# A change to a kernel

A Trainium2 kernel in raw Bass for eight cores. Each change is traced through the code before it is run; then its result is given, and at the end why.

## The inputs

From the reference program:

~~~python
kernel_name = 'mk_decoder_postln_d2_seqx_r4_b2f7f0'
~~~

The reference program's inputs, by name, type and shape, before any split over the cores:

~~~text
x: float32 [2, 1024, 256]
ctx_1024: float32 [2, 77, 256]
fside_1x16xSxS2_0: float32 [1, 16, 1024, 77]
mask_Bx1xSxS2_ik1: int32 [2, 1, 1024, 77]
L0_attn_gamma_h: float32 [256]
L0_attn_wq_h: float32 [256, 512]
L0_attn_wkv_h: float32 [256, 1024]
L0_attn_wo_h: float32 [512, 256]
L0_attn_ln_g: float32 [256]
L0_attn_ln_b: float32 [256]
L0_attn_wqkv_l: float32 [256, 1536]
L0_attn_wo_l: float32 [512, 256]
L0_attn_rt_q: float32 [256]
L0_attn_rt_kv: float32 [256]
L0_xattn_Wq: float32 [256, 256]
L0_xattn_bq: float32 [256]
L0_xattn_Wk: float32 [256, 256]
L0_xattn_bk: float32 [256]
L0_xattn_Wv: float32 [256, 256]
L0_xattn_bv: float32 [256]
L0_xattn_Wo: float32 [256, 256]
L0_ffn_fast_b: float32 [16, 16]
L0_ffn_w_fc: float32 [1024, 256]
L0_ffn_w_proj: float32 [256, 1024]
L0_ffn_u: float32 [1024, 16]
L0_ffn_v: float32 [16, 256]
L0_ffn_gate: float32 []
L1_attn_qkv_w: float32 [768, 256]
L1_attn_temperature: float32 [16, 1, 1]
L1_attn_proj_w: float32 [256, 256]
L1_attn_proj_b: float32 [256]
L1_xattn_w_out: float32 [256, 256]
L1_ffn_v_first: float32 [4, 512, 256]
L1_ffn_capital_shares: float32 [3]
L1_ffn_ln1_w: float32 [256]
L1_ffn_ln1_b: float32 [256]
L1_ffn_ln2_w: float32 [256]
L1_ffn_ln2_b: float32 [256]
L1_ffn_Wr: float32 [256, 256]
L1_ffn_Wv: float32 [256, 256]
L1_ffn_Wo: float32 [256, 256]
L1_ffn_Ws: float32 [256, 256]
L1_ffn_K_rwkv: float32 [2, 256, 1024]
L1_ffn_V_rwkv: float32 [2, 1024, 256]
L1_ffn_conf_rwkv: float32 [2, 256]
L1_ffn_W1: float32 [256, 256]
L1_ffn_W2: float32 [256, 256]
L1_ffn_W3: float32 [256, 256]
L1_ffn_conf_trans: float32 [256]
L1_ffn_w_diff: float32 [256]
L1_ffn_W_aff: float32 [256, 3]
L1_ffn_W_bridge: float32 [256, 256]
~~~

## The kernel

This version passes the check below. Parts that the changes do not touch are left out, as marked.

~~~python
from contextlib import ExitStack
import concourse.bass as bass
from concourse import mybir
F32 = mybir.dt.float32
FR = mybir.dt.float32r
BF16 = mybir.dt.bfloat16
I32 = mybir.dt.int32
ALU = mybir.AluOpType
ACT = mybir.ActivationFunctionType
AXX = mybir.AxisListType.X
P = 128
B, N, D = 2, 1024, 256
T = N // P
U = T // 2
DC = D // P
# ... lines 16 to 21 left out
PAD = 64
NP = N + 2 * PAD
# ... lines 24 to 35 left out
ROWS = COMB * DK + 1
# ... lines 37 to 52 left out
        self.name, self.banks, self.full, self.free = name, banks, full, free
    def bank(self, k):
        return self.banks[k % len(self.banks)]
def decoder(nc, a, out):
    ctx = ExitStack()
    with ctx:
        def sb(name, cols, dt=F32, parts=P):
            return ctx.enter_context(nc.sbuf_tensor(name, [parts] + list(cols), dt))
        def sem(name):
            return ctx.enter_context(nc.semaphore(name))
        X = sb("X", [T, D])
        with ExitStack() as space:
            OHT = space.enter_context(nc.sbuf_tensor("OHT", [P, NSEL // P, N], FR))
        XN = sb("XN", [T, D])
        XT = sb("XT", [2, DC, NP], FR)
        XO = sb("XO", [TO, D])
        XOT = sb("XOT", [DC, NO])
        quarter = sb("quarter", [U])
# ... lines 71 to 75 left out
        ctxT = sb("ctxT", [DC, S2])
        ctxV = sb("ctxV", [D], parts=S2)
        ident = sb("ident", [P])
# ... lines 79 to 87 left out
        cols = sb("cols", [32])
# ... lines 89 to 98 left out
        scol = sb("scol", [2, T])
        cnt = sb("cnt", [2, T, 3])
        rank = sb("rank", [2, T])
        ss0 = sb("ss0", [T])
# ... lines 103 to 114 left out
        def overlay(name, off, cols):
            with ExitStack() as space:
                if off:
                    space.enter_context(nc.sbuf_tensor(f"before_{name}", [P, off], F32))
                return space.enter_context(nc.sbuf_tensor(name, [P] + list(cols), FR))
# ... lines 120 to 122 left out
        oTL = XT[:].rearrange("p i c n -> p (i c n)")[:, P:P + PAIRS * N].rearrange("p (m n) -> p m n", m=PAIRS)
# ... lines 124 to 128 left out
        wqkvP = overlay("wqkvP", 7168, [2, DC, 3 * 512])
# ... lines 130 to 146 left out
        wqkv = r(0, DC, 3 * 512)
        E = r(0, 2, H0, KEYS)
        Srow = r(4096, 2, N)
# ... lines 150 to 157 left out
        xT0 = r(17408, DC, N)
        V1 = r(26624, T + 1, 512)
# ... lines 160 to 162 left out
        xs = XN[:]
# ... lines 164 to 171 left out
        xy = r(33792, 2, DC, 256)
# ... lines 173 to 182 left out
        atN = XN[0:S2].rearrange("p t d -> p (t d)")[:, 0:2 * NC].rearrange("p (e n) -> p e n", e=2)
# ... lines 184 to 186 left out
        KT = R[:, 0:8192].bitcast(BF16).rearrange("p (h n) -> p h n", h=H)
        QT = R[:, 8192:8192 + H * NO // 2].bitcast(BF16).rearrange("p (h n) -> p h n", h=H)
# ... lines 189 to 217 left out
        PS = ctx.enter_context(nc.psum_tensor("PS", [P, 8, 512], F32))
        bk = [PS[:, i, :] for i in range(8)]
        def ring(name, banks):
            return Ring(name, banks, sem(f"{name}_full"), sem(f"{name}_free"))
        A = ring("act_bank", [bk[i] for i in (0, 1, 2, 3)])
        V = ring("dve_bank", [bk[i] for i in (4, 5, 6, 7)])
        SR = ring("score_bank", [bk[i] for i in (4, 5, 6, 7)])
        TR = ring("probT_bank", [bk[i] for i in (1, 2)])
        OR = ring("wout_bank", [bk[i] for i in (0, 3)])
        S1 = ring("self_bank", [PS[:, 2 * i:2 * i + 2, :] for i in range(3)])
# ... lines 228 to 234 stand in the diff
        ld_w1 = sem("ld_w1")
        ld_wqkv1 = sem("ld_wqkv1")
        ld_wout = sem("ld_wout")
        ld_w7 = sem("ld_w7")
        ld_exp = sem("ld_exp")
        st_out = sem("st_out")
        xt_ready = sem("xt_ready")
# ... lines 242 to 252 left out
        wqkv_high = sem("wqkv_high")
# ... lines 254 to 267 left out
        ss0_ready = sem("ss0_ready")
# ... lines 269 to 293 left out
        dve_step = sem("dve_step")
        pool_step = sem("pool_step")
        ld_x = [sem(f"ld_x{u}") for u in range(U)]
        ld_bias = [sem("ld_bias0"), sem("ld_bias1")]
        marks = {}
        const_ready = sem("const_ready")
        ld_once = sem("ld_once")
        ld_routes = sem("ld_routes")
# ... lines 302 to 306 left out
        ss_ready = sem("ss_ready")
        block = ctx.enter_context(nc.Block())
        class Eng:
# ... lines 310 to 314 left out
            def steps(self):
                return self.k
            def job(self, q):
                return self.n.get(q.name, 0)
            def bank(self, q):
                return q.bank(self.job(q) - 1)
            def take(self, q):
                self.n[q.name] = self.job(q) + 1
                return self.job(q)
            def claim(self, q):
                self.n[q.name] = self.job(q) + 1
                return self.job(q) > len(q.banks)
            def space(self, q):
                return self.job(q) - len(q.banks)
            def total(self, q, k=None):
                return self.job(q) if k is None else k
# ... lines 331 to 338 left out
        def _(pe):
# ... lines 340 to 343 left out
            def accumulate(dst, pairs, first=True, last=True):
                for i, (lhsT, rhs) in enumerate(pairs):
                    ins = mm(dst, lhsT, rhs, start=(first and i == 0), stop=(last and i == len(pairs) - 1))
# ... lines 347 to 349 left out
            def turn(u, src, q=V):
                xn[0] += 1
                pe.wait_ge(xn_ready, xn[0])
                if g.claim(q):
                    pe.wait_ge(q.free, g.space(q))
                s = g.bank(q)
                for c in range(DC):
                    for j in range(2):
                        ins = pe.transpose(s[:, 256 * c + P * j:256 * c + P * j + P],
                                           src[:, 2 * u + j, P * c:P * c + P], ident[:])
                ins.then_inc(q.full, 1)
                mark("turn", q)
            def await_turned():
                pe.wait_ge(V.free, g.total(V, marks["turn"][-1]))
            def turn_own(src):
# ... lines 365 to 367 left out
                for c in range(DC):
                    for j in range(TO):
                        ins = pe.transpose(s[:, NO * c + P * j:NO * c + P * j + P], src[:, j, P * c:P * c + P], ident[:])
# ... lines 371 to 373 left out
            def xt(i, c, t):
                return XT[:, i, c, PAD + P * t:PAD + P * t + P]
            def xh(i, c, n):
                return XT[:, i, c, PAD + NC * n:PAD + NC * n + NC]
            def project(w, rhs):
                return [pair for c in range(DC) for pair in split3(lambda i: w(i, c), lambda i: rhs(i, c))]
            def mark(name, q):
                marks.setdefault(name, []).append(g.job(q))
            def routes(k):
                for n in range(NH):
                    if g.claim(A):
# ... lines 385 to 410 stand in the diff
                    accumulate(s, project(lambda i, c: wqkvP[:, i, c, P * m:P * m + P], lambda i, c: xh(i, c, n))).then_inc(A.full, 1)
            pe.wait_ge(wqkv_split, 3)
            pe.wait_ge(const_ready, CONSTS)
            for t in range(T + 1):
                if g.claim(V):
                    pe.wait_ge(V.free, g.space(V))
                s = g.bank(V)
                accumulate(s, project(lambda i, c: XT[:, i, c, P * t:P * t + P], lambda i, c: wqkvP[:, i, c, 1024:1536])).then_inc(V.full, 1)
# ... lines 419 to 426 left out
            for t in range(T):
# ... lines 428 to 439 left out
                for h in range(2):
                    ins = pe.transpose(s[:, 256 * h + P * (t % 2):256 * h + P * (t % 2) + P],
                                       OH[:, t % 4, 0, P * h:P * h + P].bitcast(F32), ident[:])
# ... lines 443 to 481 left out
            def probs(k):
# ... lines 483 to 487 left out
                for e in range(2):
                    for c in range(2):
                        ins = pe.transpose(s[:, P * (2 * e + c):P * (2 * e + c) + P],
                                           E[:, i % 2, 2 * p + e, P * c:P * c + P], ident[:])
                ins.then_inc(TR.full, 1)
            def wout(k):
# ... lines 494 to 499 left out
                for e in range(2):
                    h = DH * (2 * p + e)
                    for c in range(2):
                        v = V1[:, i + c, h:h + DH] if i < T else hv[:, c, h:h + DH]
# ... lines 504 to 506 left out
            def project_context():
                pe.wait_ge(SR.free, WP)
                pe.wait_ge(ld_once, 16 * ONCE)
                pe.wait_ge(ld_ctx, 32)
# ... lines 511 to 513 left out
                for m in range(DC):
                    accumulate(s[:, P * m:P * m + S2], [(xw[:, 1, c, P * m:P * m + P], ctxT[:, c]) for c in range(DC)])
                accumulate(s[0:S2, 256:512], [(ctxT[:, c], xw[:, 2, c]) for c in range(DC)]).then_inc(V.full, 1)
# ... lines 517 to 536 left out
            for u in range(U):
# ... lines 538 to 553 left out
                if u == U - 1:
                    turn(0, X)
# ... lines 556 to 558 left out
                for j in range(2):
# ... lines 560 to 563 left out
                    if t == 0:
                        pe.wait_ge(A.free, g.total(A, marks["ho"][0]))
# ... lines 566 to 569 left out
            turn(1, X)
            pe.wait_ge(V.free, g.total(V, marks["lr"][0]))
# ... lines 572 to 583 left out
            for n in range(NH):
                await_turned()
                for m in range(DC):
                    if n == 0 and m == DC - 1:
                        turn(2, X)
                        turn(3, X)
# ... lines 590 to 597 left out
            def silu_scores(k):
# ... lines 599 to 605 left out
                for i, (w, q) in enumerate(((0, qH), (0, qL), (1, qH))):
                    for s, j in zip(banks, heads):
                        rows = slice(32 * (j // 2), 32 * (j // 2) + 32)
# ... lines 609 to 632 left out
            for u in range(U):
                if u == U - 1:
                    turn(0, X)
# ... lines 636 to 642 left out
            turn(1, X)
            pe.wait_ge(ffn_w_ready, 2)
            for n in range(NH):
                await_turned()
                for m in range(HT):
                    if n == 0 and m == 2:
                        turn(2, X)
                        turn(3, X)
# ... lines 651 to 656 left out
            for u in range(U):
                if u == U - 1:
                    turn(0, X)
# ... lines 660 to 667 left out
            for u in range(1, U):
                turn(u, X)
# ... lines 670 to 681 left out
            def project_kv(t):
                pe.wait_ge(V.free, g.total(V, marks["turn"][t // 2 - U]))
# ... lines 684 to 757 left out
            pe.wait_ge(xn_ready, 4 * U + 1)
# ... lines 759 to 769 left out
            def cross_probs(t):
                for i in range(4):
# ... lines 772 to 775 left out
                    for h in range(4):
                        ins = pe.transpose(s[0:S2, P * h:P * h + P], SC[:, t, 4 * i + h], ident[:])
                    ins.then_inc(A.full, 1)
                mark("cp", A)
            def cross_values(t):
                pe.wait_ge(A.free, g.total(A, marks["cp"][t]))
# ... lines 782 to 813 left out
            pe.wait_ge(xn_ready, 4 * U + 3)
            turn_own(XN)
# ... lines 816 to 829 left out
            pe.wait_ge(A.free, g.total(A, marks["st"][0]))
            wide(A, W2, lambda c: ST[:, c])
            mark("ss2", A)
            pe.wait_ge(xn_ready, 4 * U + 4)
            turn_own(XN)
# ... lines 835 to 867 left out
                ins = accumulate(s[:, D * j:D * j + D], [(TT[:, c, P * j:P * j + P], w7[:, W3, c]) for c in range(DC)])
            ins.then_inc(V.full, 1)
            mark("end", V)
            pe.wait_ge(V.free, g.total(V))
            pe.wait_ge(A.free, g.total(A))
        @block.sync
        def _(sp):
# ... lines 875 to 880 stand in the diff
                (tinv[:], a["temp"].partition_broadcast(P)),
                (cap[:], a["capital"].partition_broadcast(P)),
                (quarter[:], a["quarter"].partition_broadcast(P)),
                (gatew[:, :, 0:7], a["gates"].rearrange("(c p) e -> p c e", p=P)),
                (xw[:, 0], a["Wq0"].rearrange("(c p) n -> p c n", p=P)),
                (xw[:, 1], a["Wk0"].rearrange("(c p) n -> p c n", p=P)),
                (xw[:, 2], a["Wv0"].rearrange("(c p) n -> p c n", p=P)),
                (xw[:, 3], a["Wo0"].rearrange("(c p) n -> p c n", p=P)),
            ):
                sp.dma_start(dst, src).then_inc(ld_once, 16)
            sp.wait_ge(pt_used, WP)
            sp.dma_start(W1T, a["w_fcT"].rearrange("(c p) n -> p c n", p=P)).then_inc(ld_fc, 16)
            sp.dma_start(W2T, a["w_projT"].rearrange("(c p) n -> p c n", p=P)).then_inc(ld_proj, 16)
            for dst, src in ((lr_v, a["v"]), (lr_u, a["uT"]), (lr_fb, a["fbT"])):
                sp.dma_start(dst, src).then_inc(ld_low, 16)
            sp.wait_ge(V.full, g.total(V, marks["l0"][0]))
            sp.dma_start(maskI, a["maskT"]).then_inc(ld_mask, 16)
            sp.wait_ge(V.full, g.total(V, marks["xout"][0]))
            sp.wait_ge(ffn_w_ready, 2)
            sp.dma_start(wqkv1, a["qkv1T"].rearrange("(c p) n -> p c n", p=P)).then_inc(ld_wqkv1, 16)
            sp.wait_ge(projp_zero, 1)
            for h in range(H):
                sp.dma_start(projp[32 * (h % HG):32 * (h % HG) + DK, h // HG], a["projT"][DK * h:DK * h + DK, :]).then_inc(ld_w1, 16)
            sp.dma_start(projp[DK:DK + 1, 0], a["proj_b"]).then_inc(ld_w1, 16)
            sp.wait_ge(V.full, g.total(V, marks["self"][0]))
            sp.dma_start(w_out, a["w_out"].rearrange("(c p) n -> p c n", p=P)).then_inc(ld_wout, 16)
            for t in range(TO):
                sp.dma_start(biasb[:, t], a["fside"][:, P * t:P * t + P, :].rearrange("h q k -> q h k")).then_inc(ld_bias[t], 16)
            for w in EXPERT:
                sp.dma_start(w7[:, EXPERT.index(w)], a[w].rearrange("(c p) n -> p c n", p=P)).then_inc(ld_w7, 16)
            for x in range(2):
                sp.dma_start(Krw[:, x], a["K_rwkv"][x].rearrange("(c p) n -> p c n", p=P)).then_inc(ld_exp, 16)
                sp.dma_start(Vrw[:, x], a["V_rwkv"][x].rearrange("(c p) n -> p c n", p=P)).then_inc(ld_exp, 16)
            sp.wait_ge(xn_ready, 4 * U + 5)
            sp.dma_start(out.rearrange("(t p) d -> p t d", p=P), XO[:]).then_inc(st_out, 16)
            sp.wait_ge(st_out, 16)
        @block.gpsimd
        def _(pool):
            steps = [0]
            def seq(ins):
                steps[0] += 1
                ins.then_inc(const_ready, 1)
                pool.wait_ge(const_ready, steps[0])
# ... lines 924 to 928 left out
            seq(pool.memset(ident[:], 0.0))
            sel(ident[:], ALU.not_equal, 1.0, 0, [[-1, P]], 1)
            assert steps[0] == FIRST_CONSTS
            g = Eng(pool)
            norm = [0]
            def rstd_unit(u=None):
                k = norm[0]
                norm[0] += 1
                u = k % U if u is None else u
                pool.wait_ge(ve_ready, (k + 1))
                pool.tensor_tensor(rstd[:, 2 * u:2 * u + 2], ve[:, 2 * u:2 * u + 2], nhalf[:, 0:2], ALU.pow).then_inc(rstd_ready, 1)
            for u in range(U):
# ... lines 941 to 948 left out
            assert steps[0] == MASK_CONSTS, steps[0]
            for j in range(3):
                pool.wait_ge(wqkv_high, j + 1)
                cut_j = slice(512 * j, 512 * j + 512)
                pool.tensor_tensor(wqkvP[:, 1, :, cut_j], wqkv[:, :, cut_j], wqkvP[:, 0, :, cut_j].bitcast(F32), ALU.subtract).then_inc(wqkv_split, 1)
            seq(pool.memset(XT[:, :, :, 0:PAD].bitcast(F32), 0.0))
            seq(pool.memset(XT[:, :, :, PAD + N:NP].bitcast(F32), 0.0))
# ... lines 956 to 958 left out
            sel(selden[:].rearrange("p (g m) -> p g m", g=4), ALU.not_equal, 1.0, -DK, [[-32, 4], [0, 32]], 1)
            seq(pool.memset(headm[:], 1.0))
            sel(headm[:], ALU.is_ge, 0.0, 0, [[-DK, 8]], 1)
            sel(headm[:], ALU.is_ge, 0.0, DK - 1, [[DK, 8]], -1)
            seq(pool.iota(iota[:], pattern=[[1, NSEL]], base=0, channel_multiplier=0,
                          allow_small_or_imprecise_dtypes=True))
# ... lines 965 to 971 stand in the diff
            pool.tensor_tensor(xs, X[:], rn0[:].unsqueeze(2).to_broadcast([P, T, D]), ALU.mult).then_inc(xs_plain, 1)
            pool.wait_ge(xs_plain, 1)
            pool.wait_ge(xs_high, T)
            pool.tensor_tensor(XS[:, 1], xs, XS[:, 0].bitcast(F32), ALU.subtract).then_inc(xs_split, 1)
            pool.wait_ge(A.full, g.total(A, marks["srow"][1]))
            pool.memset(kEO[:, :, :, 0:PAD], 0.0).then_inc(kpad_zero, 1)
            pool.memset(kEO[:, :, :, PAD + N:NP], 0.0).then_inc(kpad_zero, 1)
# ... lines 979 to 982 left out
            for k in range(WP):
                pool.wait_ge(rs_ready, (k + 1))
                i, h = k // PAIRS, 2 * (k % PAIRS)
                pool.tensor_tensor(E[:, i % 2, h:h + 2], E[:, i % 2, h:h + 2],
                                         rs[:, i % 2, h:h + 2].unsqueeze(2).to_broadcast([P, 2, KEYS]), ALU.mult).then_inc(e_norm, 1)
                if k == 4:
                    pool.wait_ge(ld_wheavy, 64)
                    pool.wait_ge(V.full, g.total(V, marks["hv"][0]))
# ... lines 991 to 1003 left out
            for u in range(U):
# ... lines 1005 to 1012 left out
            next_w(pool.tensor_tensor(above1, above1, wide1(sc1), ALU.mult), 4)
# ... lines 1014 to 1016 left out
            pool.wait_ge(A.free, g.total(A, marks["lowrank"][0]))
            next_w(pool.tensor_tensor(above1, above1, lowrank, ALU.add), 5)
            pool.wait_ge(w1_high, 1)
            pool.tensor_tensor(W1P[:, 1], above1, W1P[:, 0].bitcast(F32), ALU.subtract).then_inc(ffn_w_ready, 1)
            for u in range(U):
                rstd_unit()
            pool.wait_ge(V.full, g.total(V, marks["xout"][0]))
# ... lines 1024 to 1027 left out
            pool.wait_ge(A.full, g.total(A, marks["relu"][-1]))
            pool.memset(V32[:, :, :, DK + 1:32], 0.0).then_inc(v_zero, 1)
            pool.memset(V32[:, :, :, DK:DK + 1], 1.0).then_inc(v_zero, 1)
            for u in range(U):
                rstd_unit()
            for i in range(T + 1):
                cols_i = slice(i, i + 1) if i < T else slice(T, T + TO)
# ... lines 1035 to 1045 left out
            for k in range(2 * TO):
                t, half = k // 2, slice(8 * (k % 2), 8 * (k % 2) + 8)
# ... lines 1048 to 1050 left out
            rstd_unit(0)
            rstd_unit(0)
            pool.tensor_tensor(XO[:], XO[:], XP, ALU.add).then_inc(x2_ready, 1)
            rstd_unit(0)
            assert norm[0] == 4 * U + 5, norm[0]
        @block.scalar
        def _(act):
# ... lines 1058 to 1067 stand in the diff
                for c in range(DC):
                    if scale is None:
                        ins = act.activation(XOT[:, c], s[:, c], ACT.Copy)
                    else:
                        ins = act.activation(XOT[:, c], s[:, c], ACT.Identity, scale=cols[:, scale + c:scale + c + 1],
                                             bias=cols[:, bias + c:bias + c + 1])
                ins.then_inc(A.free, 1)
            turned = [0]
# ... lines 1076 to 1087 stand in the diff
                turned[0] += 1
                job = marks["turn"][U + k]
# ... lines 1090 to 1115 stand in the diff
                    for e in range(2):
                        ins = act.activation(kEO[:, m, e, PAD + NC * n:PAD + NC * n + NC], s, ACT.Copy,
                                             scale=half01[:, e:e + 1])
                    ins.then_inc(A.free, 1)
                if n == 0:
# ... lines 1121 to 1130 stand in the diff
            act.dma_start(wo_h, a["wo_h"].rearrange("(c p) n -> p c n", p=P)).then_inc(ld_wheavy, 16)
            act.dma_start(wo_l, a["wo_l"].rearrange("(c p) n -> p c n", p=P)).then_inc(ld_wheavy, 16)
            for u in range(U):
                act.wait_ge(A.full, g.take(A))
                s = g.bank(A)
                act.activation(OHT[:, :, 256 * u:256 * u + 256], s.rearrange("p (h n) -> p h n", h=2),
                               ACT.Copy).then_inc(A.free, 1)
            for m in range(PAIRS):
                act.wait_ge(A.full, g.take(A))
                s = g.bank(A)
                act.activation(hqT[:, m], s[:, 0:NSEL], ACT.Copy)
                for e in range(2):
                    ins = act.activation(hk(m)[:, e], s[:, NSEL:2 * NSEL], ACT.Copy, scale=half01[:, e:e + 1])
                ins.then_inc(A.free, 1)
            def window_exp(k):
# ... lines 1146 to 1151 left out
                for e in range(2):
                    h = 2 * p + e
                    ins = act.activation(E[:, i % 2, h], s[:, e], ACT.Exp, scale=DH ** -0.5,
                                         bias=nm[:, i % 2, h:h + 1], accum_out=sm[:, i % 2, h:h + 1])
                ins.then_inc(SR.free, 1)
            def window_out(i):
# ... lines 1158 to 1160 left out
                if i < T:
                    if i >= 1:
                        act.wait_ge(ot_low, i)
                    act.activation(oTs, s, ACT.Copy)
                    act.activation(oTH[:, :, P * i:P * i + P], s, ACT.Copy).then_inc(OR.free, 1)
                else:
                    act.activation(hqT[:, :, P * (i - T):P * (i - T) + P], s, ACT.Copy).then_inc(OR.free, 1)
# ... lines 1168 to 1174 left out
            act.activation(hoP[:, 0], s.rearrange("p (s d) -> p s d", s=2), ACT.Copy).then_inc(hoh_ready, 1)
# ... lines 1176 to 1181 left out
            for c in range(DC):
                for n in range(NH):
# ... lines 1184 to 1188 left out
                    act.activation(lowrank[:, c, NC * n:NC * n + NC], s, ACT.Copy).then_inc(A.free, 2 if last else 1)
            for n in range(NH):
                for m in range(DC):
# ... lines 1192 to 1194 left out
                    job = marks["q"][DC * n + m]
                    act.wait_ge(V.full, job)
                    act.activation(qH[:, m, NC * n:NC * n + NC], V.bank(job - 1), ACT.Identity,
                                   bias=cols[:, 6 + m:7 + m]).then_inc(qh_ready, 1)
            for k in range(SILU_UNITS):
# ... lines 1200 to 1202 left out
                act.activation(at(k), PS[0:S2, b:b + 2, :], ACT.Silu, scale=DK ** -0.5).then_inc(A.free, 2)
                if k == HIGH_AFTER:
                    act.wait_ge(w_step, 5)
                    act.activation(W1P[:, 0], above1, ACT.Copy).then_inc(w1_high, 1)
# ... lines 1207 to 1220 left out
            for u in range(U):
                evac_T(u)
            def squares(t):
                act.wait_ge(V.full, g.total(V, marks["qk"][t]))
                s = V.bank(marks["qk"][t] - 1)
# ... lines 1226 to 1230 left out
            def split_evac(i):
                for hh in range(2):
                    act.wait_ge(A.full, g.take(A))
                    s = g.bank(A).bitcast(BF16).rearrange("p (h n) -> p h n", h=8)
                    if i < T:
                        dst = KT[0:ROWS, 8 * hh:8 * hh + 8, P * i:P * i + P]
                    else:
                        dst = QT[0:ROWS, 8 * hh:8 * hh + 8, P * (i - T):P * (i - T) + P]
                    act.activation(dst, s[0:ROWS], ACT.Copy).then_inc(A.free, 1)
# ... lines 1240 to 1253 left out
            for k in range(2 * TO):
                t, half = k // 2, slice(8 * (k % 2), 8 * (k % 2) + 8)
                act.wait_ge(sc_shift, k + 1)
                act.activation(SC[:, t, half], SC[:, t, half], ACT.Exp, scale=DK ** -0.5).then_inc(sc_exp, 1)
            for t in range(TO):
                for i in range(4):
                    act.wait_ge(A.full, g.take(A))
                    s = g.bank(A)
                    act.activation(PTx[:, t, 4 * i:4 * i + 4], s[0:S2].rearrange("p (h q) -> p h q", h=4),
                                   ACT.Copy).then_inc(A.free, 1)
            evac_own(18, 20)
            for dst, fn in ((SG, ACT.Sigmoid), (ST, ACT.Copy), (SS2, ACT.Sigmoid)):
                act.wait_ge(A.full, g.take(A))
                act.activation(dst, g.bank(A).rearrange("p (m n) -> p m n", m=DC), fn).then_inc(A.free, 1)
# ... lines 1268 to 1275 left out
        def _(dve):
            tt, ts, stt = dve.tensor_tensor, dve.tensor_scalar, dve.scalar_tensor_tensor
            g = Eng(dve)
            def done(ins):
                ins.then_inc(dve_step, g.step())
                dve.wait_ge(dve_step, g.steps())
            unit = [0]
            def stats(u, q=None, of=X, to=None, scale=None):
                x = of[:, 2 * u:2 * u + 2]
                to = of if to is None else to
                if q is not None:
                    dve.wait_ge(q.full, g.take(q))
                    s = g.bank(q).rearrange("p (t d) -> p t d", t=2)
                    if scale is None:
                        tt(to[:, 2 * u:2 * u + 2], s, x, ALU.add).then_inc(q.free, 1)
                        dve.wait_ge(q.free, g.total(q))
                    else:
                        tt(Y, s, scale[:].unsqueeze(1).to_broadcast([P, 2, D]), ALU.mult).then_inc(q.free, 1)
                        dve.wait_ge(q.free, g.total(q))
                        tt(to[:, 2 * u:2 * u + 2], Y, x, ALU.add).then_inc(dve_step, g.step())
                        dve.wait_ge(dve_step, g.steps())
                for j in range(2):
                    ins = dve.bn_stats(st[:, 2 * u + j], to[:, 2 * u + j])
                ins.then_inc(dve_step, g.step())
                dve.wait_ge(dve_step, g.steps())
                for j in range(2):
                    ins = dve.bn_aggr(mv[:, 2 * u + j], st[:, 2 * u + j])
                ins.then_inc(dve_step, g.step())
                dve.wait_ge(dve_step, g.steps())
                ts(ve[:, 2 * u:2 * u + 2], mv[:, 2 * u:2 * u + 2, 1], EPS, None, ALU.add).then_inc(ve_ready, 1)
            def normalise(u, dst, src=X):
                unit[0] += 1
                dve.wait_ge(rstd_ready, (unit[0]))
                for t in (2 * u, 2 * u + 1):
# ... lines 1310 to 1315 stand in the diff
            turned = [0]
            def split_T(u):
                turned[0] += 1
                g.take(V)
                dve.wait_ge(xth_ready, turned[0])
                tt(XT[:, 1, :, PAD + 256 * u:PAD + 256 * u + 256], g.bank(V).rearrange("p (c n) -> p c n", c=DC),
                   XT[:, 0, :, PAD + 256 * u:PAD + 256 * u + 256].bitcast(F32), ALU.subtract).then_inc(V.free, 1)
            def norm_all(dst, q=None, loaded=False, before=None, after=None, scale=None):
                for u in range(U):
                    if loaded:
                        dve.wait_ge(ld_x[u], 16)
                    if before:
                        before(u)
                    if q is not None and u == U - 1:
                        split_T(0)
                    stats(u, q, scale=scale)
                    if q is not None and u == U - 1:
                        split_T(1)
                    if u >= 1:
                        normalise(u - 1, dst)
                normalise(U - 1, dst)
                if after:
                    after()
                if q is not None:
                    split_T(2)
                    split_T(3)
            dve.wait_ge(const_ready, 1)
            dve.wait_ge(ld_routes, 32)
            for k in range(2):
# ... lines 1345 to 1355 stand in the diff
                    dve.wait_ge(dve_step, (scraps[-4]))
                scraps.append(g.k + 1)
# ... lines 1358 to 1368 stand in the diff
                        if hi > lo:
                            ts(scrap(hi - lo), Srow[:, k, lo:hi], me, 0.0, op, ALU.add,
                                       accum_out=cnt[:, k, t, i:i + 1]).then_inc(dve_step, g.step())
                    stt(scrap(P), Srow[:, k, P * t:P * t + P], me, upto[:], ALU.is_equal, ALU.mult,
                        accum_out=cnt[:, k, t, 2:3]).then_inc(dve_step, g.step())
            dve.wait_ge(dve_step, g.steps())
            dve.tensor_reduce(rank[:], cnt[:], AXX, ALU.add).then_inc(dve_step, g.step())
            for t in range(T + 1):
                g.take(V)
            dve.wait_ge(dve_step, g.steps())
            dve.wait_ge(const_ready, CONSTS)
            for t in range(T):
                if t >= 4:
                    dve.wait_ge(A.full, g.total(A, marks["oh"][t // 2 - 2]))
                for k in range(2):
                    ins = ts(OH[:, t % 4, k], iota[:], rank[:, k, t:t + 1], None, ALU.is_equal)
                ins.then_inc(oh_ready, 1)
            for k in range(2):
                for c in range(DC):
                    dve.wait_ge(V.full, g.take(V))
                    ts(xsel[:, k, c], g.bank(V)[:, 0:NSEL], cols[:, 4 + c:5 + c], float(D) ** 0.5, ALU.mult,
                       ALU.mult).then_inc(V.free, 1)
# ... lines 1391 to 1393 left out
            def window_max(k):
# ... lines 1395 to 1397 left out
                dve.tensor_reduce(mx[:, i % 2, 2 * p:2 * p + 2], s, AXX, ALU.max).then_inc(dve_step, g.step())
                dve.wait_ge(dve_step, g.steps())
                ts(nm[:, i % 2, 2 * p:2 * p + 2], mx[:, i % 2, 2 * p:2 * p + 2], -(DH ** -0.5), None,
                         ALU.mult).then_inc(nm_ready, 1)
# ... lines 1402 to 1418 left out
            done(ts(tinv[:], tinv[:], 1.0 / DK, None, ALU.mult))
            done(stt(negc[:], tinv[:], -1.0, tinv[:], ALU.mult, ALU.min))
            dve.wait_ge(V.full, g.take(V))
            s = g.bank(V)
            for m in range(DC):
                ins = stt(kblk0[:, m], s[:, P * m:P * m + S2].unsqueeze(1).to_broadcast([P, 8, S2]), cols[:, 8 + m:9 + m],
                    headm[:].unsqueeze(2).to_broadcast([P, 8, S2]), ALU.add, ALU.mult)
# ... lines 1426 to 1429 left out
            for e in range(2):
                ins = tt(vp[:, :, e, DK * e:DK * e + DK], v[:, :, e], bv[:, :, e], ALU.add)
            ins.then_inc(V.free, 1)
            dve.wait_ge(hoh_ready, 1)
            s = A.bank(marks["ho"][0] - 1).rearrange("p (s d) -> p s d", s=2)
            tt(hoP[:, 1], s, hoP[:, 0].bitcast(F32), ALU.subtract).then_inc(A.free, 1)
            dve.wait_ge(abs_ready, 1)
            tt(sum1, absW1[:, 0], absW1[:, 1], ALU.add).then_inc(abs_sum, 1)
            dve.wait_ge(abs_ready, 2)
            dve.tensor_reduce(sum2, absW2.rearrange("p k d -> p d k"), AXX, ALU.add).then_inc(abs_sum, 1)
            def halves(lo, hi, scale):
                ts(hi, scale, 0.5, None, ALU.mult)
                ts(lo, scale, -0.5, None, ALU.mult).then_inc(dve_step, g.step())
                dve.wait_ge(dve_step, g.steps())
            def scales(u):
                if u == 2:
                    for n in range(NH):
                        dve.wait_ge(V.full, g.take(V))
                        ts(sc1[:, NC * n:NC * n + NC], g.bank(V), 1.0 / D, 1e-5, ALU.mult, ALU.max).then_inc(V.free, 1)
                    dve.wait_ge(V.full, g.take(V))
                    ts(lr_p, g.bank(V)[0:RANK, 0:D], cols[0:RANK, 12:13], None, ALU.mult).then_inc(V.free, 1)
                if u == 3:
                    dve.wait_ge(V.full, g.take(V))
                    ts(sc2[:], g.bank(V)[:, 0:D], 1.0 / HID, 1e-5, ALU.mult, ALU.max).then_inc(V.free, 1)
            def low_query(n, m):
                g.take(V)
                dve.wait_ge(qh_ready, DC * n + m + 1)
                cut = slice(NC * n, NC * n + NC)
                stt(qL[:, m, cut], g.bank(V), cols[:, 6 + m:7 + m], qH[:, m, cut].bitcast(F32), ALU.add, ALU.subtract).then_inc(V.free, 1)
# ... lines 1459 to 1469 left out
            norm_all(X, V, before=scales, after=between_turns)
# ... lines 1471 to 1475 left out
            ts(maskN, maskI, 0.0, None, ALU.not_equal).then_inc(mask_ready, 1)
# ... lines 1477 to 1481 left out
            for k in range(SILU_UNITS):
                n = k // (4 * DC)
                dve.wait_ge(A.free, g.total(A, marks["silu"][0] + 2 * (k + 1)))
                tt(at(k), at(k), maskN[:, NC * n:NC * n + NC].unsqueeze(1).to_broadcast([S2, 2, NC]), ALU.mult).then_inc(masked, 1)
# ... lines 1486 to 1490 left out
            norm_all(X, V)
            for k in range(NH * HT):
                n, m = k // HT, k % HT
                dve.wait_ge(A.free, g.total(A, marks["relu"][k]))
                tt(sqf[:, k % 2], hr[:, k % 4], hr[:, k % 4], ALU.mult).then_inc(dve_step, g.step())
                dve.wait_ge(dve_step, g.steps())
                dve.wait_ge(sqh_ready, k + 1)
                tt(SQ[:, n, 1, m], sqf[:, k % 2], SQ[:, n, 0, m].bitcast(F32), ALU.subtract).then_inc(sq_ready, 1)
            norm_all(X, V, scale=sc2)
            for u in range(U):
                own_rows, rows = XO[:].rearrange("p t d -> p (t d)"), X[:, 2 * u:2 * u + 2].rearrange("p t d -> p (t d)")
                if u == 0:
                    ins = ts(own_rows, rows, quarter[:, 0:1], None, ALU.mult)
                else:
                    ins = stt(own_rows, rows, quarter[:, u:u + 1], own_rows, ALU.mult, ALU.add)
                if u < U - 1:
                    ins.then_inc(dve_step, g.step())
                    dve.wait_ge(dve_step, g.steps())
# ... lines 1509 to 1513 left out
            ins.then_inc(dve_step, g.step())
            for t in range(T + 1):
# ... lines 1516 to 1518 left out
                if t < T:
                    if t >= 2:
                        dve.wait_ge(A.full, g.total(A, marks["split"][t - 2]))
                        dve.wait_ge(qs_ready, t - 1)
                    x, rest, i = heads(s, 0), heads(r1, t % 2), t % 2
                    ts(part(i, 1, 0, 1, 3), rep(x, 3), rqk[:, t:t + 1], None, ALU.mult).then_inc(dve_step, g.step())
                    dve.tensor_copy(V32[:, t, :, 0:DK], heads(s, 1))
                    dve.wait_ge(dve_step, g.steps())
                    stt(rest, x, rqk[:, t:t + 1], part(i, 1, 0), ALU.mult, ALU.subtract).then_inc(V.free, 1)
                    dve.wait_ge(V.free, g.total(V))
                    dve.tensor_copy(part(i, 1, 3, 1, 2), rep(rest, 2)).then_inc(mid_ready, 1)
                else:
                    for j in range(TO):
                        ins = stt(heads(qkn, j), heads(s, j), rqk[:, T + j:T + j + 1],
                                  tinv[:].unsqueeze(2).to_broadcast([P, H, DK]), ALU.mult, ALU.mult)
# ... lines 1534 to 1542 left out
            for hg in range(HG):
# ... lines 1544 to 1550 left out
                tt(OTp[:, hg], OS, RC, ALU.mult).then_inc(ot_ready, 1)
            dve.wait_ge(vpad1_zero, 1)
            for m in range(DC):
                tt(kblk1[:, m], ctxT[:, m].unsqueeze(1).to_broadcast([P, 8, S2]),
                   headm[:].unsqueeze(2).to_broadcast([P, 8, S2]), ALU.mult)
            v = ctxV[:].rearrange("p (i e d) -> p i e d", e=2, d=DK)
# ... lines 1557 to 1560 left out
            stats(0, V, XO)
            normalise(0, XO, XO)
            def cross_max(k):
                t, half = k // 2, slice(8 * (k % 2), 8 * (k % 2) + 8)
                dve.wait_ge(ld_bias[t], 16)
                for i in range(2 * (k % 2), 2 * (k % 2) + 2):
                    dve.wait_ge(V.full, g.take(V))
                    s = g.bank(V)[:, 0:4 * S2].rearrange("p (h k) -> p h k", h=4)
                    tt(SC[:, t, 4 * i:4 * i + 4], s, biasb[:, t, 4 * i:4 * i + 4], ALU.add).then_inc(V.free, 1)
                dve.wait_ge(V.free, g.total(V))
                dve.tensor_reduce(mx[:, t, half], SC[:, t, half], AXX, ALU.max).then_inc(mx_ready, 1)
            def cross_norm(k):
                t, half = k // 2, slice(8 * (k % 2), 8 * (k % 2) + 8)
                dve.wait_ge(sc_exp, k + 1)
                done(dve.tensor_reduce(sm[:, t, half], SC[:, t, half], AXX, ALU.add))
                done(dve.reciprocal(rs[:, t, half], sm[:, t, half]))
                tt(SC[:, t, half], SC[:, t, half], rs[:, t, half].unsqueeze(2).to_broadcast([P, 8, S2]), ALU.mult).then_inc(en_ready, 1)
# ... lines 1578 to 1586 left out
            stats(0, V, XO)
            normalise(0, XO, XO)
            dve.wait_ge(xn_ready, unit[0])
            stats(0, None, XO)
            normalise(0, XN, XO)
            dve.wait_ge(A.free, g.total(A, marks["sg"][0]))
            dve.wait_ge(V.full, g.take(V))
            tt(G, g.bank(V).rearrange("p (m n) -> p m n", m=DC), SG, ALU.mult).then_inc(V.free, 1)
            stats(0, V, XO, XP)
            normalise(0, XN, XP)
            def shares():
# ... lines 1598 to 1604 left out
                def step(ins):
                    ins.then_inc(dve_step, g.step())
                    dve.wait_ge(dve_step, g.steps())
                step(tt(bids[:], conf, cap[:].unsqueeze(1).to_broadcast([P, TO, 3]), ALU.mult))
                step(tt(bids[:], bids[:], lg[:, :, 3:4].to_broadcast([P, TO, 3]), ALU.mult))
                step(tt(bids[:], bids[:], lg[:, :, 4:7], ALU.add))
# ... lines 1611 to 1617 left out
                step(ts(dd[:], conf, 1e-6, None, ALU.add))
                tt(win[:], win[:], cc[:], ALU.mult)
                step(dve.reciprocal(dd[:], dd[:]))
                step(tt(dd[:], dd[:], conf, ALU.mult))
                step(tt(cc[:], dd[:], win[:], ALU.mult))
            for x in range(2):
                for i in range(HT // 2):
                    dve.wait_ge(A.free, g.total(A, marks["expert_relu"][HT // 2 * x + i]))
                    he = He[:, x, 2 * i:2 * i + 2]
                    tt(he, he, he, ALU.mult).then_inc(sq_ready, 1)
            shares()
            dve.wait_ge(V.full, g.take(V))
            dve.wait_ge(A.free, g.total(A, marks["ss2"][0]))
            tt(TT, g.bank(V).rearrange("p (m n) -> p m n", m=DC), SS2, ALU.mult).then_inc(V.free, 1)
# ... lines 1632 to 1674 left out
    for core in range(CORES):
# ... lines 1676 to 1691 left out
~~~

## The check

Each version is built for the chip and then run in the instruction-level simulator with its race detector on. The run must end, and the outputs must be finite and agree with the reference within bounds. A version can fail by a data race, a semaphore race, a deadlock, NaN or inf, wrong values, a read of memory that it has not written, or a refusal by the build. The simulator fills memory that was never written with NaN and refuses most reads of bytes that still belong to an earlier tile.

## Change 1, to the kernel above

~~~diff
--- before.py
+++ after.py
@@ -228,7 +228,8 @@
         O1 = ring("sout_bank", [bk[6]])
         R1 = ring("den_bank", [bk[7]])
         ld_xT = sem("ld_xT")
-        ld_wqkv = sem("ld_wqkv")
+        ld_wqkv = [sem(f"ld_wpart{j}") for j in range(3)]
+        xy_ready = sem("xy_ready")
         ld_ctx = sem("ld_ctx")
         ld_wheavy = sem("ld_wheavy")
         ld_mask = sem("ld_mask")
@@ -385,26 +386,30 @@
                         pe.wait_ge(A.free, g.space(A))
                     accumulate(g.bank(A), [(rtb[:, k, c], xT0[:, c, NC * n:NC * n + NC]) for c in range(DC)]).then_inc(A.full, 1)
                 mark("srow", A)
+            def columns_of(k):
+                pe.wait_ge(A.free, g.total(A, marks["srow"][k]))
+                if g.claim(V):
+                    pe.wait_ge(V.free, g.space(V))
+                for t in range(T):
+                    ins = pe.transpose(g.bank(V)[:, t:t + 1], Srow[0:1, k, P * t:P * t + P], ident[0:1, 0:1])
+                ins.then_inc(V.full, 1)
+            turn(0, XN, A)
+            turn(1, XN, A)
             pe.wait_ge(rtb_ready, 1)
             pe.wait_ge(ld_xT, 16)
             routes(0)
-            turn(0, XN, A)
-            turn(1, XN, A)
-            routes(1)
             turn(2, XN, A)
             turn(3, XN, A)
-            pe.wait_ge(A.free, g.total(A, marks["srow"][1]))
-            if g.claim(V):
-                pe.wait_ge(V.free, g.space(V))
-            for k in range(2):
-                for t in range(T):
-                    ins = pe.transpose(g.bank(V)[:, T * k + t:T * k + t + 1], Srow[0:1, k, P * t:P * t + P], ident[0:1, 0:1])
-            ins.then_inc(V.full, 1)
+            columns_of(0)
             for n in range(NH):
                 pe.wait_ge(xt_ready, U // NH * (n + 1))
                 for m in range(2 * PAIRS):
                     if n == 0 and m % PAIRS == 0:
+                        if m:
+                            routes(1)
                         pe.wait_ge(wqkv_split, m // PAIRS + 1)
+                    if (n, m) == (1, 0):
+                        columns_of(1)
                     if g.claim(A):
                         pe.wait_ge(A.free, g.space(A))
                     s = g.bank(A)
@@ -875,6 +880,12 @@
             g = Eng(sp)
             for u in range(U):
                 sp.dma_start(X[:, 2 * u:2 * u + 2], a["x"][256 * u:256 * u + 256, :].rearrange("(t p) d -> p t d", p=P)).then_inc(ld_x[u], 16)
+            sp.dma_start(xT0, a["xT"].rearrange("(c p) n -> p c n", p=P)).then_inc(ld_xT, 16)
+            for j in range(3):
+                cut_j = slice(512 * j, 512 * j + 512)
+                sp.dma_start(wqkv[:, :, cut_j], a["wqkv_l"][:, cut_j].rearrange("(c p) n -> p c n", p=P)).then_inc(ld_wqkv[j], 16)
+            sp.dma_start(ctxT[:], a["ctxT"].rearrange("(c p) n -> p c n", p=P)).then_inc(ld_ctx, 16)
+            sp.dma_start(ctxV[:], a["ctx"]).then_inc(ld_ctx, 16)
             for dst, src in (
                 (cols[:, 12:13], a["gate"].partition_broadcast(P)),
                 (bvb[:], a["bv"].partition_broadcast(S2)),
@@ -965,7 +976,9 @@
             seq(pool.memset(vpad0[:], 0.0))
             seq(pool.memset(unseen[:], NEG))
             assert steps[0] == CONSTS, steps[0]
-            pool.wait_ge(ss0_ready, 2)
+            pool.wait_ge(ss_ready, T)
+            pool.tensor_scalar(ss0[:], ss0[:], 1e-24, None, ALU.max).then_inc(ss0_ready, 1)
+            pool.wait_ge(ss0_ready, 1)
             pool.tensor_tensor(rn0[:], ss0[:], nhalf[:, 0:T], ALU.pow).then_inc(rn0_ready, 1)
             pool.wait_ge(rn0_ready, 1)
             pool.wait_ge(A.full, g.total(A, marks["turn"][U - 1]))
@@ -1058,10 +1071,6 @@
             g = Eng(act)
             act.dma_start(cols[:, 14:26], a["vecB"]).then_inc(ld_routes, 16)
             act.dma_start(cols[:, 0:10], a["vecA"]).then_inc(ld_routes, 16)
-            act.dma_start(xT0, a["xT"].rearrange("(c p) n -> p c n", p=P)).then_inc(ld_xT, 16)
-            act.dma_start(wqkv, a["wqkv_l"].rearrange("(c p) n -> p c n", p=P)).then_inc(ld_wqkv, 16)
-            act.dma_start(ctxT[:], a["ctxT"].rearrange("(c p) n -> p c n", p=P)).then_inc(ld_ctx, 16)
-            act.dma_start(ctxV[:], a["ctx"]).then_inc(ld_ctx, 16)
             def evac_own(scale=None, bias=None):
                 act.wait_ge(A.full, g.take(A))
                 s = g.bank(A).rearrange("p (c n) -> p c n", c=DC)
@@ -1076,12 +1085,11 @@
             def evac_scaled(u):
                 act.wait_ge(A.full, g.take(A))
                 s = g.bank(A).rearrange("p (c n) -> p c n", c=DC)
-                if u >= 2:
-                    act.wait_ge(xt_ready, u - 1)
-                for plain in (True, False):
-                    for c in range(DC):
-                        dst = xy[:, u % 2, c] if plain else XT[:, 0, c, PAD + 256 * u:PAD + 256 * u + 256]
-                        ins = act.activation(dst, s[:, c], ACT.Identity, scale=cols[:, c:c + 1], bias=cols[:, 2 + c:3 + c])
+                for c in range(DC):
+                    if c == DC - 1:
+                        act.wait_ge(xy_ready, u + 1)
+                    ins = act.activation(XT[:, 0, c, PAD + 256 * u:PAD + 256 * u + 256], s[:, c], ACT.Identity,
+                                         scale=cols[:, c:c + 1], bias=cols[:, 2 + c:3 + c])
                 ins.then_inc(A.free, 1)
             def evac_T(u):
                 k = turned[0]
@@ -1090,26 +1098,35 @@
                 act.wait_ge(V.full, job)
                 act.activation(XT[:, 0, :, PAD + 256 * u:PAD + 256 * u + 256],
                                V.bank(job - 1).rearrange("p (c n) -> p c n", c=DC), ACT.Copy).then_inc(xth_ready, 1)
-            for t in range(T):
-                if t % 2 == 0:
-                    act.wait_ge(ld_x[t // 2], 16)
+            def square(t):
                 act.activation(junkq[:, t], X[:, t], ACT.Square, accum_out=ss0[:, t:t + 1]).then_inc(ss_ready, 1)
-            act.wait_ge(ld_wqkv, 16)
-            for j in range(3):
-                act.activation(wqkvP[:, 0, :, 512 * j:512 * j + 512], wqkv[:, :, 512 * j:512 * j + 512], ACT.Copy).then_inc(wqkv_high, 1)
-            for k in range(2):
+            def route_rows(k):
                 for n in range(NH):
                     act.wait_ge(A.full, g.take(A))
                     act.activation(Srow[:, k, NC * n:NC * n + NC], g.bank(A), ACT.Copy).then_inc(A.free, 1)
-                if k == 0:
-                    act.wait_ge(ld_routes, 32)
-                evac_scaled(2 * k)
-                evac_scaled(2 * k + 1)
+            def weights_high(j):
+                act.wait_ge(ld_wqkv[j], 16)
+                act.activation(wqkvP[:, 0, :, 512 * j:512 * j + 512], wqkv[:, :, 512 * j:512 * j + 512], ACT.Copy).then_inc(wqkv_high, 1)
+            act.wait_ge(ld_routes, 32)
+            evac_scaled(0)
+            evac_scaled(1)
+            route_rows(0)
+            evac_scaled(2)
+            evac_scaled(3)
+            for j in range(3):
+                weights_high(j)
+            for u in range(U):
+                act.wait_ge(ld_x[u], 16)
             act.wait_ge(const_ready, MASK_CONSTS)
             for n in range(NH):
                 for m in range(PAIRS):
                     act.wait_ge(A.full, g.take(A))
                     act.activation(qT[:, m, NC * n:NC * n + NC], g.bank(A), ACT.Copy).then_inc(A.free, 1)
+                    if n == 0:
+                        square(2 * m)
+                        square(2 * m + 1)
+                if n == 0:
+                    route_rows(1)
                 for m in range(PAIRS):
                     act.wait_ge(A.full, g.take(A))
                     s = g.bank(A)
@@ -1121,10 +1138,10 @@
                     act.wait_ge(rn0_ready, 1)
                     for t in range(T):
                         act.activation(XS[:, 0, t], X[:, t], ACT.Copy, scale=rn0[:, t:t + 1]).then_inc(xs_high, 1)
-            act.wait_ge(V.free, 1)
+            act.wait_ge(V.free, 2)
             for t in range(T + 1):
-                act.wait_ge(V.full, t + 2)
-                act.activation(V1[:, t], V.bank(t + 1), ACT.Copy).then_inc(V.free, 1)
+                act.wait_ge(V.full, t + 3)
+                act.activation(V1[:, t], V.bank(t + 2), ACT.Copy).then_inc(V.free, 1)
             act.wait_ge(V.full, g.total(V, marks["v1"][0]))
             act.dma_start(wq_h, a["wq_h"].rearrange("(c p) n -> p c n", p=P)).then_inc(ld_wheavy, 16)
             act.dma_start(wkv_h, a["wkv_h"].rearrange("(c p) n -> p c n", p=P)).then_inc(ld_wheavy, 16)
@@ -1310,6 +1327,12 @@
                     ins = ts(dst[:, t], src[:, t], mv[:, t, 0:1], rstd[:, t:t + 1], ALU.subtract, ALU.mult)
                 ins.then_inc(xn_ready, 1)
             def split_scaled(u):
+                dve.wait_ge(A.full, g.total(A, marks["turn"][u]))
+                s = A.bank(marks["turn"][u] - 1).rearrange("p (c n) -> p c n", c=DC)
+                for c in range(DC):
+                    ins = ts(xy[:, u % 2, c], s[:, c], cols[:, c:c + 1], cols[:, 2 + c:3 + c], ALU.mult, ALU.add)
+                ins.then_inc(xy_ready, 1)
+                dve.wait_ge(xy_ready, u + 1)
                 dve.wait_ge(A.free, g.total(A, marks["turn"][u]))
                 tt(XT[:, 1, :, PAD + 256 * u:PAD + 256 * u + 256], xy[:, u % 2],
                    XT[:, 0, :, PAD + 256 * u:PAD + 256 * u + 256].bitcast(F32), ALU.subtract).then_inc(xt_ready, 1)
@@ -1345,11 +1368,16 @@
                 for c in range(DC):
                     ins = ts(rtb[:, k, c], ones[:], cols[:, 14 + 2 * k + c:15 + 2 * k + c], None, ALU.mult)
             ins.then_inc(rtb_ready, 1)
-            norm_all(XN, loaded=True)
-            dve.wait_ge(ss_ready, T)
-            ts(ss0[:], ss0[:], 1e-24, None, ALU.max).then_inc(ss0_ready, 2)
             for u in range(U):
-                split_scaled(u)
+                dve.wait_ge(ld_x[u], 16)
+                stats(u)
+                if u >= 1:
+                    normalise(u - 1, XN)
+                if u >= 2:
+                    split_scaled(u - 2)
+            normalise(U - 1, XN)
+            split_scaled(2)
+            split_scaled(3)
             scraps = []
             def scrap(n):
                 if len(scraps) >= 4:
@@ -1358,11 +1386,12 @@
                 return junk[:, (len(scraps) - 1) % 4, 0:n]
             dve.wait_ge(const_ready, MASK_CONSTS)
             dve.memset(cnt[:], 0.0).then_inc(dve_step, g.step())
-            dve.wait_ge(V.full, g.take(V))
-            dve.tensor_copy(scol[:], g.bank(V)[:, 0:2 * T].rearrange("p (k t) -> p k t", k=2)).then_inc(V.free, 1)
-            dve.wait_ge(V.free, g.total(V))
-            dve.wait_ge(dve_step, g.steps())
             for k in range(2):
+                dve.wait_ge(V.full, g.take(V))
+                dve.tensor_copy(scol[:, k], g.bank(V)[:, 0:T]).then_inc(V.free, 1)
+                dve.wait_ge(V.free, g.total(V))
+                if k == 0:
+                    dve.wait_ge(dve_step, g.steps())
                 for t in range(T):
                     me = scol[:, k, t:t + 1]
                     for i, (lo, hi, op) in enumerate(((0, P * t, ALU.is_gt), (P * t, N, ALU.is_ge))):
~~~

### Trace

1. Hunks in order.
 - Semaphores: `ld_wqkv` becomes three, `xy_ready` is new.
 - PE: `turn(0)`/`turn(1)` move ahead of `routes(0)`. `routes(1)` moves into the n=0 projection loop at m=4. The Srow transposes become `columns_of(0)` and `columns_of(1)`, two V jobs instead of one.
 - SP: takes over the loads of `xT0`, `wqkv` (three parts), `ctxT` and `ctxV`.
 - Pool: clamps `ss0` itself after `ss_ready >= T`.
 - ACT: the four loads leave. `evac_scaled` writes only XT and waits `xy_ready` before its last c. Squares move into the q loop, `route_rows(1)` sits between q and k, and the V1 offsets grow by one.
 - DVE: `split_scaled` computes `xy` from A's PSUM bank. The first norm loop is opened up, and ranking consumes one V job per k.

2. A jobs on PE, with NH=2 and PAIRS=4 (two 512-wide halves, four pairs): turn0=1, turn1=2, srow0=3,4, turn2=5, turn3=6, q=7..10, srow1=11,12, k=13..16, then n=1. ACT consumes evac 0,1; route_rows(0); evac 2,3; four q; route_rows(1); four k. The sequences agree job for job. `marks["turn"]` is 1,2,5,6 and `marks["srow"]` is 4,12, so Pool's `marks["turn"][U - 1]` is 6, after every turn read of XN.

3. Can the start deadlock? Job 5 needs `A.free >= 1`, from `evac_scaled(0)`, whose last c needs `xy_ready >= 1`. DVE supplies that in `split_scaled(0)`, called at u=2 after `normalise(1, XN)`. It needs `A.full >= 1`, and turn(0) needs only `xn_ready >= 1`. DVE then waits `A.free >= 1`, after ACT has already received xy_ready. For u=2, A.full 5 follows routes(0), whose inputs are `rtb_ready` and `ld_xT`. Nothing in this chain waits on a later DVE unit, so no cycle appears.

4. The V ring: jobs 1 and 2 are the columns, V1 is 3..11. DVE raises `V.free` to 1, then 2. ACT waits `V.free >= 2`, then `V.full >= t + 3` and reads `V.bank(t + 2)`: t=0 reads job 3, t=8 reads job 11. PE job 5 needs free 1, job 7 needs 3 (the first V1 evacuation), and job 11 needs 7. DVE takes 2+9=11, matching PE. ACT cannot add to V.free before DVE's second increment, so neither DVE wait is met by a wrong increment.

5. Is Srow ready per k? `columns_of(k)` waits `A.free >= 4` or `12`. V.full 1 and 2 follow, so the DVE reads of `Srow[:, k, ...]` come after the ACT writes. In the n=1 trip, columns_of(1) reaches `A.free >= 12` through route_rows(1), which ACT issues before the k evacuations. That closes it.

6. Weights: each part has its own semaphore at 16, so one part's engine increments cannot fill another's count. The three copies raise `wqkv_high` to 1, 2, 3, and Pool answers with `wqkv_split`. PE waits 1 at m=0 and 2 at m=4. ACT's wait for MASK_CONSTS is met before Pool blocks on wqkv_high, as the assertion's place shows.

7. Does routes(1) still find xT0 intact? The view starts at word 17408 and holds 2·1024 words. Pool's kEO memsets wait `A.full >= 12`, and ACT's kEO writes consume jobs 13 and up, after both routes(1) jobs. The addresses of qT and kEO are left out, so overlap with the q writes cannot be decided here.

8. Squares: ACT waits all four `ld_x` before them. Pool waits `ss_ready >= 8`, clamps, waits `ss0_ready >= 1`, then applies pow. DVE's old `ss_ready` wait is gone, but DVE no longer touches ss0. junkq's address is left out, so its new coexistence with qT and junk is undecided.

9. xy reuse: unit 2 writes `xy[:, 0]` after unit 0's subtraction read it. Between them DVE waited `xy_ready >= 2`, raised by a later DVE instruction. VectorE's queue is strict FIFO by the Trainium skill's tensor-engine page, so that read came earlier. The RAW inside a unit is closed by `dve.wait_ge(xy_ready, u + 1)`. The columns 0 to 3 come with vecA, covered by `dve.wait_ge(ld_routes, 32)`. One PSUM tensor input with SBUF pointer scalars is legal.

10. Are the two readers of the turned bank ordered? DVE waits `A.full >= marks["turn"][u]`, then reads `s[:, 0]` and `s[:, 1]`. ACT waits the same A.full and reads `s[:, 0]` at once, since its wait stands under `if c == DC - 1:`, and DC=2. So ACT's c=0 read has no edge to either DVE read. For u=0: job 1, bank 0, 128 partitions; ACT's c=0 spans columns 0..255, DVE 0..511. The same holds for jobs 2, 5 and 6.

11. Does a later wait close this? `dve.wait_ge(A.free, ...)` stands after DVE's PSUM reads, and the xy_ready wait orders only ACT's c=1. The bank's release is therefore safe, but the first pair of reads stays open. The Trainium skill's PSUM page counts ScalarE read with VectorE read on one bank and quadrant as a collision, with wrong data for readers. The old form had ACT alone read this bank.

12. Elsewhere the printed double readers are serial: split_T waits `xth_ready`, low_query waits `qh_ready`, and the hoP subtraction waits `hoh_ready`. Only the new pair overlaps. For u=0 DVE probably arrives late, but for u=2 and 3 both engines may wake on the same A.full.

13. Weighing: job numbers, V offsets, loads and deadlock chains close. The unprinted addresses of junkq and qT leave a smaller doubt. The open place is the unordered ACT/DVE access to one bank, a PSUM conflict by the hardware rule. Both accesses are reads, so a detector that asks for a write would let it through, and the values would then agree. The forecast is a PSUM bank conflict reported as a data race, with moderate confidence.

Verdict before the run: it fails with a data race (chance of passing: 46 in 100).

### Result

The version failed with a data race.

~~~text
PsumBankConflict: PSUM bank conflict (core 0): Activation READ(PS) and the earlier DVE READ(PS) both use PSUM bank 0, partitions 0-31, and nothing orders them: the earlier instruction is DVE instruction #25 and engine Activation is only synchronized with DVE instructions through #16.
Prior Instruction I-3770 : DVE TensorScalarPtr out=[dt.float32@R_set+34048:[[34816, 128], [1, 256]]] in=[dt.float32@PS_set+256:[[4096, 128], [1, 256]], dt.float32@cols_set+1:[[32, 128], [1, 1]], dt.float32@cols_set+3:[[32, 128], [1, 1]]] op0=AluOpType.mult reverse0=False op1=AluOpType.add reverse1=False apply_transpose=False is_tensor_scalar_addr=False is_scalar_tensor_tensor=False is_tensor_tensor_scan=False negate_second_output=False  update:S[xy_ready]++1
Current Instruction I-3017 : ACT Activation wait:S[act_bank_full]>=1 out=[dt.float32r@XT_set+64:[[4608, 128], [1, 256]]] in=[dt.float32@PS_set:[[4096, 128], [1, 256]], dt.float32@cols_set+2:[[32, 128], [1, 1]], dt.float32@cols_set:[[32, 128], [1, 1]], 0] func=ActivationFunctionType.Identity 
~~~

## Trying a fix

Step 10 found this fault. The Activation read waiting for `act_bank_full` >= 1, into XT+64, is ACT's c=0 of unit 0; DVE instruction #25, from PS+256, is `split_scaled`'s c=1. Activation knows DVE only through #16, because its `xy_ready` wait comes after that read.

~~~diff
--- before.py
+++ after.py
@@ -1086,7 +1086,6 @@
                 act.wait_ge(A.full, g.take(A))
                 s = g.bank(A).rearrange("p (c n) -> p c n", c=DC)
+                act.wait_ge(xy_ready, u + 1)
                 for c in range(DC):
-                    if c == DC - 1:
-                        act.wait_ge(xy_ready, u + 1)
                     ins = act.activation(XT[:, 0, c, PAD + 256 * u:PAD + 256 * u + 256], s[:, c], ACT.Identity,
                                          scale=cols[:, c:c + 1], bias=cols[:, 2 + c:3 + c])
~~~

Both ACT reads of each turned bank now follow DVE's last read, for all four units. No count changes: DVE raises `xy_ready` before it waits for `A.free`, and ACT already needed that increment before its release, so no new cycle arises. PE's bank reuse also stays behind both readers. The remaining risk is a second fault in left-out addresses, such as `qT` over `xT0` or `junkq` over live data. Chance of passing: 82 in 100.

The patched version passed the check.

The run confirms that waiting for `xy_ready` ahead of both ACT reads clears the conflict; the patched version was not run on a chip. The patch cures the fault and adds no order beyond what the bank needs. It gives up the overlap of ACT's c=0 read with DVE's two reads. The forecast's risk about `qT` and `junkq`, a guess at left-out addresses, did not show in the run. No other printed place needs mending.

## Why change 1 failed

The rule that decides the case, in the message and on the Trainium skill's PSUM page, goes by bank and quadrant, reads included, so disjoint columns do not help. Before the change ACT alone read the four units turned into A's banks; DVE's subtraction took `xy` and XT from SBUF.

A chip can be harmed: by that page, overlapping ScalarE and VectorE reads of one bank and quadrant raise `PSUM_COLLISION` and mostly return wrong data. Whether these two overlap there is not run.

The trace in hindsight. The verdict was right. Step 10 decided it, and step 11 supplied the rule. The counts in steps 2 to 6 recount correctly, including `A.free` 4 and 12 and V jobs 1 to 11. Step 12's "For u=0 DVE probably arrives late" was a guess: for unit 0 the message names DVE's read as the earlier. Its "Only the new pair overlaps" rests partly on left-out lines, since `squares` also takes a V bank and the lines that use it are not printed. The result settles step 13's doubt, "a detector that asks for a write would let it through": this one reports two reads. Steps 7 and 8 left addresses undecided because the lines are not printed; the patched version keeps those parts of the change and passed.

To carry over. When a change gives a PSUM bank a second reader on another engine, check that each access of one engine is ordered before or after each access of the other in the same bank and quadrant, the first as well as the last; this holds for ScalarE and VectorE reads too, even on disjoint columns.
